# A change to a kernel

A Trainium2 kernel in Tile for eight cores. Each change is traced through the code before it is run; then its result is given, and at the end why.

## The inputs

From the reference program:

~~~python
kernel_name = 'mk_recurrent_d1_jaxref_r8_e9e358'
_drawn_inputs = setup_float32
def setup_float32(seed: int=0):
    np.random.seed(seed)
    _w = jnp.asarray
    def _L0_attn_setup():
        import jax, jax.numpy as jnp
        import numpy as np
        D_MODEL = 128
        NUM_HEADS = 16
        HEAD_DIM = D_MODEL // NUM_HEADS
        WINDOW = 128
        SCALE = HEAD_DIM ** (-0.5)
        key = jax.random.key(0)
        ks = jax.random.split(key, 5)
        B, S = (2, 256)
        x = jax.random.normal(ks[0], (B, S, D_MODEL), dtype=jnp.float32)
        init = lambda k: jax.random.normal(k, (D_MODEL, D_MODEL), dtype=jnp.float32) * D_MODEL ** (-0.5)
        return {'x': x, 'Wq': init(ks[1]), 'Wk': init(ks[2]), 'Wv': init(ks[3]), 'Wo': init(ks[4])}
    _L0_attn_in = _L0_attn_setup()
    def _L0_ffn_setup():
        import jax, jax.numpy as jnp
        import numpy as np
        E, D, F = (8, 128, 512)
        B, S = (4, 256)
        def _layernorm(x, g, b, eps=1e-05):
            mu = jnp.mean(x, axis=-1, keepdims=True)
            var = jnp.var(x, axis=-1, keepdims=True)
            return (x - mu) * jax.lax.rsqrt(var + eps) * g + b
        key = jax.random.key(0)
        ks = jax.random.split(key, 5)
        return {'input_features': jax.random.normal(ks[0], (B, S, D), jnp.float32), 'centroids': jax.random.normal(ks[1], (E, D), jnp.float32) * 0.1, 'ln_g': jnp.ones((E, D), jnp.float32), 'ln_b': jnp.zeros((E, D), jnp.float32), 'w1': jax.random.normal(ks[2], (E, F, D), jnp.float32) * (1.0 / np.sqrt(D).astype(np.float32)), 'b1': jnp.zeros((E, F), jnp.float32), 'w2': jax.random.normal(ks[3], (E, D, F), jnp.float32) * (1.0 / np.sqrt(F).astype(np.float32)), 'b2': jnp.zeros((E, D), jnp.float32)}
    _L0_ffn_in = _L0_ffn_setup()
    _d = {'L0_attn_x': _L0_attn_in['x'], 'L0_attn_Wq': _L0_attn_in['Wq'], 'L0_attn_Wk': _L0_attn_in['Wk'], 'L0_attn_Wv': _L0_attn_in['Wv'], 'L0_attn_Wo': _L0_attn_in['Wo'], 'L0_ffn_centroids': _L0_ffn_in['centroids'], 'L0_ffn_ln_g': _L0_ffn_in['ln_g'], 'L0_ffn_ln_b': _L0_ffn_in['ln_b'], 'L0_ffn_w1': _L0_ffn_in['w1'], 'L0_ffn_b1': _L0_ffn_in['b1'], 'L0_ffn_w2': _L0_ffn_in['w2'], 'L0_ffn_b2': _L0_ffn_in['b2']}
    _x0 = _d['L0_attn_x']
    _d['L0_attn_x'] = jax.random.normal(jax.random.fold_in(jax.random.key(0), 1), (4, 512, 128), dtype=_x0.dtype)
    del _x0
    return _d
def setup_float32(seed=0):
    import zlib
    import numpy as np
    out = dict(_drawn_inputs(seed))
    spreads = {'L0_ffn_ln_g': (1.0, 0.6),
     'L0_ffn_ln_b': (0.0, 0.8),
     'L0_ffn_b1': (0.0, 0.8),
     'L0_ffn_b2': (0.0, 0.8)}
    factors = {}
    for name, (base, spread) in spreads.items():
        noise = np.random.default_rng([zlib.crc32(name.encode()), seed]).standard_normal(out[name].shape)
        drawn = base * np.exp(spread * noise) if base else spread * noise
        out[name] = jnp.asarray(drawn.astype(out[name].dtype))
    for name, factor in factors.items():
        out[name] = (out[name] * factor).astype(out[name].dtype)
    return out
def setup_inputs():
    return {k: jnp.asarray(v).astype(jnp.bfloat16) for k, v in setup_float32(0).items()}
~~~

## The kernel

This version passes the check below.

~~~python
import numpy as np
import ml_dtypes
import concourse.bass as bass
from concourse import mybir
from concourse.libnrt import PhysicalAddress, logical_to_physical_core_id
from concourse.replica_groups import get_dma_mask_from_physical
from concourse.kernels.custom_comms.mesh import tile_mesh_allgather_device
BF = mybir.dt.bfloat16
F32 = mybir.dt.float32
U32 = mybir.dt.uint32
I32 = mybir.dt.int32
ALU = mybir.AluOpType
ACTF = mybir.ActivationFunctionType
AX = mybir.AxisListType
EPS = 1e-5
SCALE = 8.0 ** -0.5
BIG = 1e30
CAP = 64
SAFE = 64.0
GROUPS = [list(range(8))]
def input_shard_spec():
    all8 = ("core_a", "core_b", "hbm")
    return {
        "L0_attn_x": (("core_a", "core_b"), None, None),
        "L0_ffn_ln_g": (all8, None),
        "L0_ffn_ln_b": (all8, None),
        "L0_ffn_w1": (all8, None, None),
        "L0_ffn_b1": (all8, None),
        "L0_ffn_w2": (all8, None, None),
    }
def kernel(tc, ins, outs):
    nc = tc.nc
    x = ins["L0_attn_x"]
    out = outs[0]
    eye = np.eye(128, dtype=np.float32)
    k_np = np.zeros((128, 476), np.float32)
    k_np[:, 0:128] = eye
    k_np[:, 128:256] = eye[::-1]
    for p in range(128):
        k_np[p, 256 + (p // 8) % 4] = 1.0
    k_np[:, 260:268] = np.arange(8)
    k_np[:, 268:284] = np.tile(256 * np.arange(8), 2)
    k_np[:, 332:460] = np.triu(np.ones((128, 128)))
    for p in range(128):
        k_np[p, 460 + p // 8] = 1.0
    s_row = (256 * np.arange(8)[:, None] + np.arange(1, CAP + 1)[None, :]).reshape(1, 512)
    s_np = np.zeros((128, 644), np.float32)
    s_np[:, 0:512] = s_row
    s_np[:, 512:516] = s_row.reshape(4, 128).T
    s_np[:, 516:644] = eye
    c_s = nc.inline_tensor(s_np.astype(np.float16), name="c_slots")
    c_k = nc.inline_tensor(k_np.astype(ml_dtypes.bfloat16), name="c_const")
    nc.scalar.preload_act_table_set("natural_log_exp_and_others")
    with (
        tc.tile_pool(name="sb", bufs=1) as sb,
        tc.tile_pool(name="wp", bufs=10) as wkp,
        tc.tile_pool(name="wh", bufs=4) as wkh,
        tc.psum_pool(name="ps", bufs=1) as ps,
    ):
        def pair(tag, shape, dt, name):
            return ps.tile(shape, dt, name=name, tag=tag)
        def bank(tag, shape, dt, name):
            return ps.tile(shape, dt, name=name, tag=tag)
        x4 = sb.tile([128, 4, 128], BF, name="x4")
        nc.sync.dma_start(out=x4[:], in_=x[0].rearrange("(k p) d -> p k d", p=128))
        cid = sb.tile([128, 476], BF, name="cid")
        nc.scalar.dma_start(out=cid[:], in_=c_k[:, :])
        ident = cid[:, 0:128]
        base = cid[:, 268:284]
        tri = cid[:, 332:460]
        heads = cid[:, 460:476]
        wnat = sb.tile([128, 4, 128], BF, name="wnat")
        nc.sync.dma_start(out=wnat[:, 1, :], in_=ins["L0_attn_Wk"][:, :])
        nc.scalar.dma_start(out=wnat[:, 0, :], in_=ins["L0_attn_Wq"][:, :])
        w1n = sb.tile([128, 4, 128], BF, name="w1n")
        nc.sync.dma_start(out=w1n[:].rearrange("p c d -> p (c d)"), in_=ins["L0_ffn_w1"][0].rearrange("(p c) d -> p (c d)", c=4))
        w2n = sb.tile([128, 512], BF, name="w2n")
        nc.scalar.dma_start(out=w2n[:], in_=ins["L0_ffn_w2"][0])
        nc.sync.dma_start(out=wnat[:, 2, :], in_=ins["L0_attn_Wv"][:, :])
        nc.sync.dma_start(out=wnat[:, 3, :], in_=ins["L0_attn_Wo"][:, :])
        F16 = mybir.dt.float16
        kc = sb.tile([128, 644], F16, name="kc")
        nc.sync.dma_start(out=kc[:], in_=c_s[:, :])
        keys = kc[:, 0:512]
        gb = sb.tile([128, 2], BF, name="gb")
        nc.gpsimd.dma_start(out=gb[:, 0:1], in_=ins["L0_ffn_ln_g"][0].rearrange("(p o) -> p o", o=1))
        nc.gpsimd.dma_start(out=gb[:, 1:2], in_=ins["L0_ffn_ln_b"][0].rearrange("(p o) -> p o", o=1))
        b1r = sb.tile([128, 512], BF, name="b1r")
        nc.vector.memset(b1r[:], 0.0)
        nc.gpsimd.dma_start(out=b1r[0:1, :], in_=ins["L0_ffn_b1"][:, :])
        cent = sb.tile([128, 128], BF, name="cent")
        nc.vector.memset(cent[:], 0.0)
        nc.gpsimd.dma_start(out=cent[0:8, :], in_=ins["L0_ffn_centroids"][:, :])
        b2n = sb.tile([128, 128], BF, name="b2n")
        nc.vector.memset(b2n[:], 0.0)
        nc.gpsimd.dma_start(out=b2n[0:8, :], in_=ins["L0_ffn_b2"][:, :])
        E = mybir.EngineType
        order = tc.manual_schedule(engines={E.PE, E.Activation, E.DVE, E.Pool})
        order.__enter__()
        zeros = sb.tile([128, 512], BF, name="zeros")
        nc.vector.memset(zeros[:], 0.0)
        warm = bank("y", [128, 512], F32, "warm")
        for i in range(7):
            nc.tensor.matmul(warm[:], lhsT=zeros[:, 0:128], rhs=zeros[:], start=True, stop=True, skip_group_check=True)
        vh = nc.vector.partition_id() % 2
        sh = nc.sync.partition_id() % 2
        xe = sb.tile([128, 256], BF, name="xe")
        nc.sync.dma_start(out=xe[0:64, :], in_=x[0][bass.ds(sh * 384, 128), :].rearrange("(p t) d -> p (t d)", t=2))
        nc.sync.dma_start(out=xe[64:128, :], in_=x[0][bass.ds(sh * 128 + 128, 128), :].rearrange("(p t) d -> p (t d)", t=2))
        ones = sb.tile([128, 128], BF, name="ones")
        nc.vector.memset(ones[:], 1.0)
        on128 = sb.tile([128, 128], BF, name="on128")
        nc.vector.memset(on128[:], 1.0 / 128.0)
        vaug = sb.tile([128, 3, 16, 9], BF, name="vaug")
        nc.vector.memset(vaug[:, :, :, 8:9], 1.0)
        every = sb.tile([128, 7, 256], BF, name="every")
        nc.vector.memset(every[:], 0.0)
        xa = x4[:, bass.ds(vh * 3, 1), :].rearrange("p o d -> p (o d)")
        xb_ = x4[:, bass.ds(vh + 1, 1), :].rearrange("p o d -> p (o d)")
        xc = x4[:, bass.ds(2 - vh, 1), :].rearrange("p o d -> p (o d)")
        xs = [xa, xb_, xc]
        st = sb.tile([128, 3, 6], F32, name="st")
        mv = sb.tile([128, 3, 2], F32, name="mv")
        vv = sb.tile([128, 5], F32, name="vv")
        rr = sb.tile([128, 5], F32, name="rr")
        half = sb.tile([128, 3], F32, name="half")
        nc.vector.memset(half[:, 0:1], -0.5)
        nc.vector.memset(half[:, 1:3], 0.5)
        z = sb.tile([128, 3, 128], BF, name="z")
        zr = sb.tile([128, 384], BF, name="zr")
        zw = pair("c", [128, 1024], F32, "zw")
        zps = zw[:, 0:512].bitcast(BF)
        wf = zw[:, 512:1024]
        wt = sb.tile([128, 3, 128], BF, name="wt")
        aps = pair("b", [128, 2048], BF, "aps")
        cf = sb.tile([128, 12], F32, name="cf")
        ij = sb.tile([128, 128], BF, name="ij")
        kT = sb.tile([128, 384], BF, name="kT")
        qb = sb.tile([128, 256], BF, name="qb")
        qm = sb.tile([128, 4, 256], BF, name="qm")
        w1t = sb.tile([128, 512], BF, name="w1t")
        wsend1 = sb.tile([128, 512], BF, name="wsend1")
        wsend2 = sb.tile([128, 512], BF, name="wsend2")
        def normal(b, r):
            nc.vector.tensor_scalar(out=z[:, b, :], in0=xs[b], scalar1=mv[:, b, 0:1], scalar2=rr[:, r:r + 1], op0=ALU.subtract, op1=ALU.mult)
        gbf = sb.tile([128, 2], F32, name="gbf")
        nc.gpsimd.tensor_copy(gbf[:], gb[:])
        gn = sb.tile([128, 1], F32, name="gn")
        nc.gpsimd.tensor_scalar(out=gn[:], in0=gbf[:, 1:2], scalar1=gbf[:, 0:1], scalar2=1.0 / 128.0, op0=ALU.subtract, op1=ALU.mult)
        mone = sb.tile([128, 256], BF, name="mone")
        nc.gpsimd.affine_select(out=mone[:, 128:256], in_=ones[:], pattern=[[1, 128]], base=0, channel_multiplier=-1, compare_op=ALU.is_ge, fill=0.0)
        nc.gpsimd.affine_select(out=mone[:, 0:128], in_=ones[:], pattern=[[-1, 128]], base=0, channel_multiplier=1, compare_op=ALU.is_ge, fill=0.0)
        wgt = sb.tile([128, 2, 128], BF, name="wgt")
        nc.gpsimd.memset(wgt[:], 0.0)
        fold = sb.tile([128, 128], BF, name="fold")
        nc.gpsimd.tensor_scalar(out=fold[:], in0=ident, scalar1=gbf[:, 0:1], scalar2=gn[:], op0=ALU.mult, op1=ALU.add)
        for i in range(2):
            nc.tensor.transpose(aps[:, i * 128:(i + 1) * 128], wnat[:, i, :], ident)
        wps = pair("a", [128, 2048], BF, "wps")
        for c in range(4):
            nc.tensor.transpose(wps[:, c * 128:(c + 1) * 128], w1n[:, c, :], ident)
        for b in range(2):
            nc.vector.bn_stats(st[:, b, :], xs[b])
        for b in range(2):
            nc.vector.bn_aggr(mv[:, b, :], st[:, b, :])
        nc.vector.tensor_scalar_add(vv[:, 0:2], mv[:, 0:2, 1], EPS)
        nc.vector.tensor_scalar(out=vv[:, 2:4], in0=mv[:, 0:2, 1], scalar1=1.0 + EPS, scalar2=EPS + EPS * EPS, op0=ALU.mult, op1=ALU.add)
        nc.scalar.activation(rr[:, 0:4], vv[:, 0:4], ACTF.Ln)
        nc.scalar.activation(rr[:, 0:4], rr[:, 0:4], ACTF.Exp, scale=-0.5)
        nc.scalar.preload_act_table_set("exp_and_others")
        nc.vector.tensor_copy(ij[:], cid[:, bass.ds(vh * 128, 128)])
        nc.vector.tensor_copy(cf[:], cid[:, 256:268])
        normal(0, 0)
        normal(1, 1)
        for b in range(2):
            nc.tensor.transpose(zps[:, b * 128:(b + 1) * 128], z[:, b, :], ij[:])
        nc.vector.tensor_copy(wt[:, 0:2, :].rearrange("p a b -> p (a b)"), aps[:, 0:256])
        nc.vector.bn_stats(st[:, 2, :], xs[2])
        for b in range(2):
            nc.tensor.transpose(aps[:, 512 + b * 128:640 + b * 128], z[:, b, :], ident)
        nc.tensor.transpose(aps[:, 768:896], cent[:], ident)
        nc.tensor.transpose(aps[:, 256:384], wnat[:, 2, :], ident)
        w2v = w2n[:].rearrange("d (p c) -> d c p", c=4)
        nc.vector.tensor_copy(zr[:, 0:256], zps[:, 0:256])
        nc.vector.bn_aggr(mv[:, 2, :], st[:, 2, :])
        zn = sb.tile([128, 256], BF, name="zn")
        nc.vector.tensor_copy(zn[:], aps[:, 512:768])
        nc.vector.tensor_scalar_add(vv[:, 4:5], mv[:, 2, 1:2], EPS)
        nc.gpsimd.tensor_tensor(out=rr[:, 4:5], in0=vv[:, 4:5], in1=half[:, 0:1], op=ALU.pow)
        rat = sb.tile([128, 2], F32, name="rat")
        centT = sb.tile([128, 8], BF, name="centT")
        nc.vector.tensor_copy(centT[:], aps[:, 768:776])
        qps = bank("o", [128, 512], F32, "qps")
        kps = bank("y", [128, 512], F32, "kps")
        nc.tensor.matmul(qps[:, 0:256], lhsT=wt[:, 0, :], rhs=zr[:, 0:256], start=True, stop=True)
        nc.tensor.matmul(kps[:, 0:256], lhsT=wt[:, 1, :], rhs=zr[:, 0:256], start=True, stop=True)
        nc.scalar.copy(w1t[:], wps[:, 0:512])
        nc.vector.tensor_scalar(out=qm[:, 0, :], in0=qps[:, 0:256], scalar1=cf[:, 0:1], scalar2=None, op0=ALU.mult)
        nc.scalar.copy(kT[:, 0:256], kps[:, 0:256])
        nc.tensor.matmul(wf, lhsT=fold[:], rhs=w1t[:], start=True, stop=False)
        nc.tensor.matmul(wf.rearrange("d (c p) -> d c p", c=4), lhsT=on128[:], rhs=b1r[:].rearrange("o (p c) -> o c p", c=4), start=False, stop=True)
        nc.scalar.copy(wsend1[:], wf)
        normal(2, 4)
        nc.vector.tensor_copy(qb[:], qps[:, 0:256])
        wot = sb.tile([128, 128], BF, name="wot")
        sqk = sb.tile([128, 384], BF, name="sqk")
        sqq = sb.tile([128, 256], BF, name="sqq")
        def qmask(m):
            nc.vector.tensor_scalar(out=qm[:, m, :], in0=qb[:], scalar1=cf[:, m:m + 1], scalar2=None, op0=ALU.mult)
        def squares_k():
            nc.vector.tensor_tensor(out=sqk[:], in0=kT[:], in1=kT[:], op=ALU.mult)
        wall1 = sb.tile([128, 8, 512], BF, name="wall1")
        wall2 = sb.tile([128, 8, 512], BF, name="wall2")
        coll = tc.collective(replica_groups=GROUPS, shared_outs=[wall1[:], wall2[:]], sems=2)
        cw = coll.__enter__()
        def send1():
            return cw.remote_dma_broadcast_einops(wall1[:], wsend1[:], remote_sem=cw.sems[0], repeat="R p f -> S p R f")
        def send2(i1):
            i2 = cw.remote_dma_broadcast_einops(wall2[:], wsend2[:], remote_sem=cw.sems[1], repeat="R p f -> S p R f")
            cw.wait_inc(cw.sems[0], i1, acquire=[wall1[:]])
            cw.wait_inc(cw.sems[1], i2, acquire=[wall2[:]])
            coll.__exit__(None, None, None)
        opened = []
        def pv(P, gi, c0, kb, qb, h):
            nc.tensor.matmul(ops[:, qb * 144 + h * 9:qb * 144 + h * 9 + 9], lhsT=P[:, gi, c0:c0 + 128], rhs=vaug[:, kb, h, :],
                             start=not opened, stop=False, skip_group_check=True)
            opened.append(1)
        def keep_ge(ap, sign, n):
            nc.gpsimd.affine_select(out=ap, in_=ap, pattern=[[0, n], [-sign, 128]], base=0, channel_multiplier=sign,
                                    compare_op=ALU.is_ge, fill=0.0)
        def less_max(S, gi, c0, qb, h, nm):
            nc.tensor.matmul(S[:, gi, c0:c0 + 128], lhsT=nm[:, qb, h:h + 1].to_broadcast([128, 128]), rhs=ident, start=False, stop=True, skip_group_check=True)
        class Unit:
            def __init__(self, kind, gp, m=None):
                self.kind, self.gp, self.m = kind, gp, m
                self.heads = (lambda gi, mm: 4 * (2 * gp + gi) + mm)
            def mm(self, tag, nm=None):
                S = self.S = pair(tag, [128, 2, 512], F32, "S")
                gp, m = self.gp, self.m
                kw = dict(stop=(nm is None), skip_group_check=True)
                if self.kind == "ab":
                    for kb in range(2):
                        for gi in range(2):
                            r = slice(32 * (2 * gp + gi), 32 * (2 * gp + gi) + 32)
                            nc.tensor.matmul(S[:, gi, kb * 256:kb * 256 + 256], lhsT=kT[r, kb * 128:kb * 128 + 128], rhs=qm[r, m, :], start=True, **kw)
                            for qb_ in range(2 if nm is not None else 0):
                                less_max(S, gi, kb * 256 + qb_ * 128, qb_, self.heads(gi, m), nm)
                else:
                    for m in range(4):
                        for gi in range(2):
                            r = slice(32 * (2 * gp + gi), 32 * (2 * gp + gi) + 32)
                            nc.tensor.matmul(S[:, gi, m * 128:m * 128 + 128], lhsT=kT[r, 256:384], rhs=qm[r, m, 128:256], start=True, **kw)
                            if nm is not None:
                                less_max(S, gi, m * 128, 1, self.heads(gi, m), nm)
            def exp(self):
                self.P = wkp.tile([128, 2, 512], BF, name="P")
                nc.scalar.activation(self.P[:], self.S[:], ACTF.Exp, scale=SCALE)
            def mask(self, dve=False):
                P = self.P
                if dve:
                    nc.vector.tensor_tensor(out=P[:, :, 128:384], in0=P[:, :, 128:384], in1=mone[:].unsqueeze(1).to_broadcast([128, 2, 256]), op=ALU.mult)
                    return
                if self.kind == "ab":
                    keep_ge(P[:, :, 128:256], 1, 2)
                    keep_ge(P[:, :, 256:384], -1, 2)
                else:
                    keep_ge(P[:].rearrange("p g (m q) -> p (g m) q", m=4), -1, 8)
            def pv(self):
                P = self.P
                for gi in range(2):
                    if self.kind == "ab":
                        h = self.heads(gi, self.m)
                        pv(P, gi, 0, 0, 0, h)
                        pv(P, gi, 384, 1, 1, h)
                        pv(P, gi, 128, 0, 1, h)
                        pv(P, gi, 256, 1, 0, h)
                    else:
                        for m in range(4):
                            pv(P, gi, m * 128, 2, 1, self.heads(gi, m))
            def all(self, tag, nm):
                self.mm(tag, nm)
                self.exp()
                self.mask()
                self.pv()
        bad = sb.tile([128, 4], F32, name="bad")
        bmax = sb.tile([1, 2], F32, name="bmax")
        badb = sb.tile([128, 2], BF, name="badb")
        flag = sb.tile([1, 1], I32, name="flag")
        def squares_q():
            nc.vector.tensor_tensor(out=sqq[:], in0=qb[:], in1=qb[:], op=ALU.mult)
        def bound_mm(aff):
            for i, src in enumerate([sqk[:, 0:128], sqk[:, 128:256], sqk[:, 256:384], sqq[:, 0:128], sqq[:, 128:256]]):
                nc.tensor.matmul(aff[:, 16 * i:16 + 16 * i], lhsT=src, rhs=heads, start=True, stop=True, skip_group_check=True)
        def bound(aff):
            nc.vector.tensor_reduce(out=bad[:, 0:1], in_=aff[:, 0:48], op=ALU.max, axis=AX.X)
            nc.vector.tensor_reduce(out=bad[:, 1:2], in_=aff[:, 48:80], op=ALU.max, axis=AX.X)
        def overflow():
            nc.vector.scalar_tensor_tensor(out=pos[:], in0=mif[:], scalar=-256.0, in1=key[:], op0=ALU.mult, op1=ALU.add)
            nc.vector.tensor_reduce(out=bad[:, 2:3], in_=pos[:], op=ALU.max, axis=AX.X)
            nc.vector.tensor_scalar(out=bad[:, 3:4], in0=bad[:, 2:3], scalar1=CAP + 0.5, scalar2=1e15, op0=ALU.is_gt, op1=ALU.mult)
            nc.vector.tensor_scalar(out=badb[:], in0=bad[:, 0:2], scalar1=bad[:, 3:4], scalar2=None, op0=ALU.add)
        def late_mm():
            lps = pair("a", [128, 1024], F32, "lps")
            bound_mm(lps)
            for b in range(2):
                nc.tensor.matmul(lps[:, 256 + b * 128:384 + b * 128], lhsT=wgt[:, b, :], rhs=ident, start=True, stop=True, skip_group_check=True)
                nc.tensor.matmul(lps[:, 512 + b * 128:640 + b * 128], lhsT=keyh[:, b:b + 1].to_broadcast([128, 128]), rhs=kc[:, 516:644], start=True, stop=True, skip_group_check=True)
            return lps
        def late2_mm():
            for b in range(2):
                nc.tensor.matmul(sps[:, 512 + b * 128:640 + b * 128], lhsT=badb[:, b:b + 1].to_broadcast([128, 128]), rhs=ident, start=True, stop=True, skip_group_check=True)
        def vproj():
            vps = bank("o", [128, 512], F32, "vps")
            for b in range(3):
                nc.tensor.matmul(vps[:, b * 128:(b + 1) * 128], lhsT=zr[:, b * 128:(b + 1) * 128], rhs=wt[:, 2, :], start=True, stop=True)
            nc.tensor.matmul(vps[:, 384:512], lhsT=wt[:, 1, :], rhs=zr[:, 256:384], start=True, stop=True)
            return vps
        def vcopy(vps):
            nc.scalar.copy(vaug[:, :, :, 0:8], vps[:, 0:384].rearrange("p (b h c) -> p b h c", b=3, h=16))
        mx = sb.tile([128, 2, 8], F32, name="mx")
        mi = sb.tile([128, 2, 8], U32, name="mi")
        al = sb.tile([128, 2], F32, name="al")
        mif = sb.tile([128, 2], F32, name="mif")
        oneh = sb.tile([128, 2, 8], BF, name="oneh")
        wgT = sb.tile([128, 256], BF, name="wgT")
        ra = sb.tile([128, 2], F32, name="ra")
        u1 = sb.tile([128, 2, 128], BF, name="u1")
        posm = sb.tile([128, 2, 8], F32, name="posm")
        key = sb.tile([128, 2], F32, name="key")
        pos = sb.tile([128, 2], F32, name="pos")
        sel = sb.tile([128, 2, 8, 64], BF, name="sel")
        selT = sb.tile([128, 4, 256], BF, name="selT")
        keyh = sb.tile([128, 2], F16, name="keyh")
        krow = sb.tile([128, 256], F16, name="krow")
        kcol = sb.tile([128, 4], F32, name="kcol")
        nc.gpsimd.tensor_copy(kcol[:], kc[:, 512:516])
        usl = sb.tile([128, 512], BF, name="usl")
        iota8 = cf[:, 4:12].unsqueeze(1).to_broadcast([128, 2, 8])
        def aff_mm():
            aff = bank("y", [128, 512], F32, "aff")
            for b in range(2):
                nc.tensor.matmul(aff[:, b * 8:(b + 1) * 8], lhsT=zn[:, b * 128:(b + 1) * 128], rhs=centT[:], start=True, stop=True)
            return aff
        def route1(aff):
            nc.tensor.matmul(aff[:, 16:32], lhsT=ident, rhs=base, start=True, stop=False, skip_group_check=True)
            nc.tensor.matmul(aff[:, 16:24], lhsT=tri, rhs=oneh[:, 0, :], start=False, stop=True, skip_group_check=True)
            nc.tensor.matmul(aff[:, 24:32], lhsT=ones[:], rhs=oneh[:, 0, :], start=False, stop=False, skip_group_check=True)
            nc.tensor.matmul(aff[:, 24:32], lhsT=tri, rhs=oneh[:, 1, :], start=False, stop=True, skip_group_check=True)
        def route2(aff):
            nc.vector.tensor_tensor(out=posm[:], in0=aff[:, 16:32].rearrange("p (b e) -> p b e", b=2), in1=oneh[:], op=ALU.mult)
            nc.vector.tensor_reduce(out=key[:], in_=posm[:], op=ALU.max, axis=AX.X)
        def route4():
            for b in range(2):
                nc.vector.tensor_scalar(out=sel[:, b].rearrange("p e s -> p (e s)"), in0=keys, scalar1=key[:, b:b + 1], scalar2=None, op0=ALU.is_equal)
        def slots_mm():
            for b in range(2):
                nc.tensor.matmul(ups[:], lhsT=u1[:, b, :], rhs=sel[:, b].rearrange("p e s -> p (e s)"), start=(b == 0), stop=(b == 1))
        def slots(ups):
            nc.vector.tensor_copy(usl[:], ups[:])
        def selt(*slices):
            for q in slices:
                nc.vector.tensor_scalar(out=selT[:, q], in0=krow[:], scalar1=kcol[:, q:q + 1], scalar2=None, op0=ALU.is_equal)
        def expert1(hp, c):
                for e in range(8):
                    nc.tensor.matmul(hp[:, e * 64:(e + 1) * 64], lhsT=wall1[:, e, c * 128:(c + 1) * 128], rhs=usl[:, e * 64:(e + 1) * 64], start=True, stop=True)
        def relu(hp):
            hT = wkh.tile([128, 512], BF, name="hT")
            nc.vector.tensor_scalar_max(hT[:], hp[:, 0:512], 0.0)
            return hT
        def expert2(hT, c):
                for e in range(8):
                    o = 64 * (e % 2)
                    nc.tensor.matmul(yacc[o:o + 64, e // 2, :], lhsT=hT[:, e * 64:(e + 1) * 64], rhs=wall2[:, e, c * 128:(c + 1) * 128],
                                     start=(c == 0 and e < 2), stop=False, skip_group_check=True)
        rl = sb.tile([128, 2, 16], F32, name="rl")
        on = sb.tile([128, 2, 16, 8], BF, name="on")
        oT = sb.tile([128, 256], BF, name="oT")
        ysl = sb.tile([128, 4, 128], BF, name="ysl")
        th = sb.tile([128, 256], F32, name="th")
        w = sb.tile([128, 256], F32, name="w")
        gt = sb.tile([128, 256], BF, name="gt")
        res = sb.tile([128, 256], BF, name="res")
        def normalize():
            nc.vector.reciprocal(rl[:], ov[:, :, :, 8])
            nc.vector.tensor_tensor(out=on[:], in0=ov[:, :, :, 0:8], in1=rl[:].unsqueeze(3).to_broadcast([128, 2, 16, 8]), op=ALU.mult)
        def mix():
            otps = pair("b", [128, 2048], BF, "otps")
            for b in range(2):
                nc.tensor.transpose(otps[:, b * 128:(b + 1) * 128], on[:, b].rearrange("p h c -> p (h c)"), ij[:])
            nc.vector.tensor_copy(oT[:], otps[:, 0:256])
        def spin(n):
            for i in range(n):
                nc.tensor.matmul(ops[:, 384:512], lhsT=zeros[:, 0:128], rhs=zeros[:, 0:128], start=False, stop=False, skip_group_check=True)
        def zero(t):
            nc.tensor.matmul(t, lhsT=zeros[:, 0:128], rhs=zeros[:], start=True, stop=True, skip_group_check=True)
        def y_mm():
            for t in range(2):
                y = yps[:, t * 128:(t + 1) * 128]
                nc.tensor.matmul(y, lhsT=zn[:, t:256:2], rhs=ident, start=(t == 0), stop=False, skip_group_check=True)
                nc.tensor.matmul(y, lhsT=wgT[:, t:256:2], rhs=b2n[:], start=False, stop=False, skip_group_check=True)
        def y_late():
            for t in range(2):
                y = yps[:, t * 128:(t + 1) * 128]
                for q in range(4):
                    nc.tensor.matmul(y, lhsT=selT[:, q, t:256:2], rhs=ysl[:, q, :], start=False, stop=(q == 3), skip_group_check=True)
        def gate():
            nc.scalar.activation(th[:], yps[:, 0:256], ACTF.Tanh, scale=0.5)
            nc.vector.scalar_tensor_tensor(out=w[:], in0=th[:], scalar=1.0, in1=yps[:, 0:256], op0=ALU.add, op1=ALU.mult)
        def project():
            for t in range(2):
                nc.tensor.matmul(sps[:, t * 128:(t + 1) * 128], lhsT=oT[:, t:256:2], rhs=wot[:], start=True, stop=True)
        def combine():
            nc.vector.scalar_tensor_tensor(out=gt[:], in0=sps[:, 0:256], scalar=0.5, in1=w[:], op0=ALU.mult, op1=ALU.mult)
            nc.vector.tensor_tensor(out=res[:], in0=gt[:], in1=xe[:], op=ALU.add)
        U = [Unit("ab", 0, 0), Unit("ab", 1, 0), Unit("ab", 0, 1), Unit("ab", 1, 1), Unit("ab", 0, 2), Unit("ab", 0, 3),
             Unit("c", 0), Unit("c", 1), Unit("ab", 1, 2), Unit("ab", 1, 3)]
        i1 = send1()
        nc.gpsimd.tensor_tensor(out=rat[:], in0=vv[:, 0:2], in1=half[:, 1:3], op=ALU.pow)
        nc.gpsimd.tensor_tensor(out=rat[:], in0=rat[:], in1=rr[:, 2:4], op=ALU.mult)
        U[0].mm("a")
        U[0].exp()
        aff = aff_mm()
        nc.tensor.transpose(aps[:, 896:1024], z[:, 2, :], ij[:])
        for c in range(4):
            nc.tensor.transpose(aps[:, 1024 + c * 128:1152 + c * 128], w2v[:, c, :], ident)
        U[1].mm("c")
        for b in range(2):
            nc.vector.max(mx[:, b, :], aff[:, b * 8:(b + 1) * 8])
        nc.scalar.activation(al[:], mx[:, :, 0], ACTF.Tanh, scale=0.5)
        U[1].exp()
        for b in range(2):
            nc.vector.max_index(mi[:, b, :], mx[:, b, :], aff[:, b * 8:(b + 1) * 8])
        nc.vector.tensor_copy(zr[:, 256:384], aps[:, 896:1024])
        nc.vector.tensor_copy(mif[:], mi[:, :, 0])
        nc.vector.tensor_copy(wt[:, 2, :], aps[:, 256:384])
        nc.vector.tensor_tensor(out=oneh[:], in0=iota8, in1=mif[:].unsqueeze(2).to_broadcast([128, 2, 8]), op=ALU.is_equal)
        qmask(1)
        nc.vector.tensor_copy(wsend2[:], aps[:, 1024:1536])
        nc.gpsimd.tensor_scalar(out=al[:], in0=al[:], scalar1=0.5, scalar2=0.5, op0=ALU.mult, op1=ALU.add)
        nc.gpsimd.tensor_tensor(out=ra[:], in0=rat[:], in1=al[:], op=ALU.mult)
        def gated(b, eng):
            eng.tensor_scalar(out=u1[:, b, :], in0=z[:, b, :], scalar1=ra[:, b:b + 1], scalar2=al[:, b:b + 1], op0=ALU.mult, op1=ALU.add)
        gated(0, nc.gpsimd)
        send2(i1)
        U[0].mask()
        vps = vproj()
        vcopy(vps)
        route1(aff)
        U[2].mm("b")
        U[2].exp()
        route2(aff)
        U[3].mm("a")
        U[3].exp()
        route4()
        gated(1, nc.vector)
        nc.vector.tensor_copy(kT[:, 256:384], vps[:, 384:512])
        nc.gpsimd.tensor_tensor(out=wgt[:, :, 0:8], in0=oneh[:], in1=al[:].unsqueeze(2).to_broadcast([128, 2, 8]), op=ALU.mult)
        nc.gpsimd.tensor_copy(keyh[:], key[:])
        U[1].mask()
        ups = bank("y", [128, 512], F32, "ups")
        qmask(2)
        qmask(3)
        for i in range(2):
            zero(ups[:])
        slots_mm()
        U[4].mm("c")
        U[4].exp()
        U[5].mm("b")
        U[5].exp()
        slots(ups)
        squares_k()
        squares_q()
        ops = bank("o", [128, 512], F32, "ops")
        ov = ops[:, 0:288].rearrange("p (b h c) -> p b h c", b=2, h=16)
        U[0].pv()
        U[2].mask()
        U[3].mask()
        U[4].mask()
        U[5].mask()
        h0 = bank("y", [128, 512], F32, "hp")
        expert1(h0, 0)
        t0 = relu(h0)
        lps = late_mm()
        nc.vector.tensor_copy(wgT[:], lps[:, 256:512])
        nc.vector.tensor_copy(krow[:], lps[:, 512:768])
        bound(lps)
        U[1].pv()
        U[2].pv()
        U[6].mm("c")
        U[6].exp()
        h2 = bank("y", [128, 512], F32, "hp")
        expert1(h2, 2)
        t2 = relu(h2)
        U[3].pv()
        U[7].mm("b")
        U[7].exp()
        h1 = pair("a", [128, 1024], F32, "hp")
        expert1(h1, 1)
        t1 = relu(h1)
        U[6].mask()
        U[7].mask()
        U[4].pv()
        U[8].mm("c")
        U[8].exp()
        yacc = bank("y", [128, 4, 128], F32, "yacc")
        expert2(t0, 0)
        expert2(t2, 2)
        U[9].mm("b")
        U[9].exp()
        U[8].mask()
        h3 = pair("a", [128, 1024], F32, "hp")
        expert1(h3, 3)
        overflow()
        selt(0, 1)
        t3 = relu(h3)
        expert2(t1, 1)
        U[5].pv()
        U[6].pv()
        expert2(t3, 3)
        selt(2)
        U[9].mask(dve=True)
        selt(3)
        yps = pair("c", [128, 1024], F32, "yps")
        nc.scalar.copy(ysl[:], yacc[:])
        for i in range(7, 10):
            U[i].pv()
        sps = pair("a", [128, 1024], F32, "sps")
        late2_mm()
        wops = sps[:, 768:1024].bitcast(BF)
        nc.tensor.transpose(wops[:, 0:128], wnat[:, 3, :], ident)
        nc.scalar.copy(wot[:], wops[:, 0:128])
        y_mm()
        normalize()
        nc.vector.tensor_reduce(out=bmax[:], in_=sps[0:1, 512:768].rearrange("o (i t) -> o i t", i=2), op=ALU.max, axis=AX.X)
        nc.vector.tensor_scalar(out=flag[:], in0=bmax[:, 0:1], scalar1=bmax[:, 1:2], scalar2=(SAFE / SCALE) ** 2, op0=ALU.mult, op1=ALU.is_gt)
        y_late()
        mix()
        gate()
        project()
        rv = nc.values_load(flag[0:1, 0:1], engines=(E.PE, E.Activation, E.DVE, E.Pool), min_val=0, max_val=1)
        with tc.If(rv > 0) as cond:
            nl = sb.tile([128, 128], BF, name="nl")
            nu = sb.tile([128, 128], BF, name="nu")
            na = sb.tile([128, 128], BF, name="na")
            cz = sb.tile([128, 128], BF, name="cz")
            nc.gpsimd.memset(cz[:], 0.0)
            nc.gpsimd.memset(na[:], -BIG)
            nc.gpsimd.affine_select(out=nl[:], in_=cz[:], pattern=[[-1, 128]], base=0, channel_multiplier=1, compare_op=ALU.is_ge, fill=-BIG)
            nc.gpsimd.affine_select(out=nu[:], in_=cz[:], pattern=[[1, 128]], base=0, channel_multiplier=-1, compare_op=ALU.is_ge, fill=-BIG)
            mm = sb.tile([128, 2, 16], F32, name="mm")
            nm = sb.tile([128, 2, 16], BF, name="nm")
            mk = dict(skip_group_check=True)
            for h in range(16):
                m, r = h % 4, slice(32 * (h // 4), 32 * (h // 4) + 32)
                S = pair("b", [128, 2, 512], F32, "S")
                nc.tensor.matmul(S[:, 0, 256:384], lhsT=ident, rhs=na[:], start=True, stop=True, **mk)
                nc.tensor.matmul(S[:, 0, 0:256], lhsT=qm[r, m, 0:128], rhs=kT[r, 0:256], start=True, stop=False, **mk)
                nc.tensor.matmul(S[:, 0, 128:256], lhsT=ident, rhs=nl[:], start=False, stop=True, **mk)
                nc.tensor.matmul(S[:, 1, 0:384], lhsT=qm[r, m, 128:256], rhs=kT[r, 0:384], start=True, stop=False, **mk)
                nc.tensor.matmul(S[:, 1, 0:128], lhsT=ident, rhs=nu[:], start=False, stop=False, **mk)
                nc.tensor.matmul(S[:, 1, 256:384], lhsT=ident, rhs=nl[:], start=False, stop=True, **mk)
                nc.vector.tensor_reduce(out=mm[:, :, h], in_=S[:, :, 0:384], op=ALU.max, axis=AX.X)
            nc.vector.tensor_scalar(out=nm[:], in0=mm[:], scalar1=-1.0, scalar2=None, op0=ALU.mult)
            zero(ops[:])
            for m in range(4):
                for gp in range(2):
                    Unit("ab", gp, m).all("b", nm)
            for gp in range(2):
                Unit("c", gp).all("b", nm)
            normalize()
            mix()
            project()
            lost = sb.tile([128, 2, 8], BF, name="lost")
            full = sb.tile([128, 2], F32, name="full")
            nc.vector.tensor_scalar(out=full[:], in0=pos[:], scalar1=CAP + 0.5, scalar2=None, op0=ALU.is_gt)
            nc.vector.tensor_tensor(out=lost[:], in0=oneh[:], in1=full[:].unsqueeze(2).to_broadcast([128, 2, 8]), op=ALU.mult)
            tp2 = pair("b", [128, 2048], BF, "tp2")
            for b in range(2):
                nc.tensor.transpose(tp2[:, b * 128:(b + 1) * 128], u1[:, b, :], ident)
                nc.tensor.transpose(tp2[0:8, 256 + b * 128:384 + b * 128], lost[:, b, :], ident)
            uT = sb.tile([128, 256], BF, name="uT")
            ng = sb.tile([128, 256], BF, name="ng")
            nc.vector.tensor_copy(uT[:], tp2[:, 0:256])
            nc.vector.memset(ng[:], 0.0)
            nc.vector.tensor_scalar(out=ng[0:8, :], in0=tp2[0:8, 256:512], scalar1=BIG, scalar2=BIG, op0=ALU.mult, op1=ALU.subtract)
            for e in range(8):
                H = pair("b", [128, 4, 256], F32, "H")
                for c in range(4):
                    nc.tensor.matmul(H[:, c, :], lhsT=ident[:, e:e + 1].to_broadcast([128, 128]), rhs=ng[:], start=True, stop=False)
                    nc.tensor.matmul(H[:, c, :], lhsT=wall1[:, e, c * 128:(c + 1) * 128], rhs=uT[:], start=False, stop=True)
                hL = wkp.tile([128, 4, 256], BF, name="P")
                nc.vector.tensor_scalar_max(hL[:], H[:], 0.0)
                for c in range(4):
                    for t in range(2):
                        nc.tensor.matmul(yps[:, t * 128:(t + 1) * 128], lhsT=hL[:, c, t:256:2], rhs=wall2[:, e, c * 128:(c + 1) * 128],
                                         start=False, stop=False, skip_group_check=True)
            gate()
            combine()
        with cond.Else():
            combine()
        order.__exit__(None, None, None)
        with tc.collective(replica_groups=GROUPS, shared_outs=[every[:]], sems=1, stream="out") as cc_:
            recv = cc_.sems[0]
            for arm in tc.SwitchCoreId([mybir.EngineType.Pool], n=512):
                rank = arm.logical % 8
                dst = PhysicalAddress.from_phys(
                    logical_to_physical_core_id(arm.logical - rank, arm.node_id_4), node_id=arm.node_id_4)
                if rank != 0:
                    mask = get_dma_mask_from_physical(arm.pa.phys, dst.phys)
                    for b in range(2):
                        d = 64 * (b ^ (rank & 1))
                        cc_.remote_dma(every[d:d + 64, rank - 1, :], res[64 * b:64 * b + 64, :], remote_sem=recv, dma_engine_mask=mask,
                                       pid=dst.pnc, routing_id=dst.rid)
                else:
                    cc_.wait_entry_barrier(synchronizes=[every[:]])
                    n_inc = 0
                    for r in range(1, 8):
                        src = logical_to_physical_core_id(arm.logical + r, arm.node_id_4)
                        n_inc += 2 * bin(get_dma_mask_from_physical(src, arm.pa.phys)).count("1")
                    cc_.wait_inc(recv, n_inc, acquire=[every[:]])
        orow = out[:, :, :].rearrange("a s d -> (a s) d").rearrange("(k p t) d -> p k (t d)", p=128, t=2)
        nc.scalar.dma_start(out=orow[:, 0, :], in_=res[:])
        nc.sync.dma_start(out=orow[:, 1:8, :], in_=every[:])
~~~

## The check

Each version is built for the chip and then run in the instruction-level simulator with its race detector on. The run must end, and the outputs must be finite and agree with the reference within bounds. A version can fail by a data race, a semaphore race, a deadlock, NaN or inf, wrong values, a read of memory that it has not written, or a refusal by the build. The simulator fills memory that was never written with NaN and refuses most reads of bytes that still belong to an earlier tile. Tile gives a tile its slot at its first write; tiles of one tag take their slots in the order in which the code first writes them, while other ready work may be reordered; a deadlock over slots is found when the kernel is built.

## Change 1, to the kernel above

~~~diff
--- before.py
+++ after.py
@@ -284,7 +284,7 @@
                 self.pv()
         bad = sb.tile([128, 4], F32, name="bad")
         bmax = sb.tile([1, 2], F32, name="bmax")
-        badb = sb.tile([128, 2], BF, name="badb")
+        badb = sb.tile([128, 2], F32, name="badb")
         flag = sb.tile([1, 1], I32, name="flag")
         def squares_q():
             nc.vector.tensor_tensor(out=sqq[:], in0=qb[:], in1=qb[:], op=ALU.mult)
@@ -299,6 +299,9 @@
             nc.vector.tensor_reduce(out=bad[:, 2:3], in_=pos[:], op=ALU.max, axis=AX.X)
             nc.vector.tensor_scalar(out=bad[:, 3:4], in0=bad[:, 2:3], scalar1=CAP + 0.5, scalar2=1e15, op0=ALU.is_gt, op1=ALU.mult)
             nc.vector.tensor_scalar(out=badb[:], in0=bad[:, 0:2], scalar1=bad[:, 3:4], scalar2=None, op0=ALU.add)
+        def check():
+            nc.gpsimd.tensor_reduce(out=bmax[:], in_=badb[:], op=ALU.max, axis=AX.C)
+            nc.gpsimd.tensor_scalar(out=flag[:], in0=bmax[:, 0:1], scalar1=bmax[:, 1:2], scalar2=(SAFE / SCALE) ** 2, op0=ALU.mult, op1=ALU.is_gt)
         def late_mm():
             lps = pair("a", [128, 1024], F32, "lps")
             bound_mm(lps)
@@ -306,9 +309,6 @@
                 nc.tensor.matmul(lps[:, 256 + b * 128:384 + b * 128], lhsT=wgt[:, b, :], rhs=ident, start=True, stop=True, skip_group_check=True)
                 nc.tensor.matmul(lps[:, 512 + b * 128:640 + b * 128], lhsT=keyh[:, b:b + 1].to_broadcast([128, 128]), rhs=kc[:, 516:644], start=True, stop=True, skip_group_check=True)
             return lps
-        def late2_mm():
-            for b in range(2):
-                nc.tensor.matmul(sps[:, 512 + b * 128:640 + b * 128], lhsT=badb[:, b:b + 1].to_broadcast([128, 128]), rhs=ident, start=True, stop=True, skip_group_check=True)
         def vproj():
             vps = bank("o", [128, 512], F32, "vps")
             for b in range(3):
@@ -504,19 +504,20 @@
         U[8].exp()
         yacc = bank("y", [128, 4, 128], F32, "yacc")
         expert2(t0, 0)
-        expert2(t2, 2)
+        h3 = pair("a", [128, 1024], F32, "hp")
+        expert1(h3, 3)
         U[9].mm("b")
         U[9].exp()
         U[8].mask()
-        h3 = pair("a", [128, 1024], F32, "hp")
-        expert1(h3, 3)
         overflow()
+        check()
+        t3 = relu(h3)
         selt(0, 1)
-        t3 = relu(h3)
+        expert2(t2, 2)
         expert2(t1, 1)
+        expert2(t3, 3)
         U[5].pv()
         U[6].pv()
-        expert2(t3, 3)
         selt(2)
         U[9].mask(dve=True)
         selt(3)
@@ -525,14 +526,11 @@
         for i in range(7, 10):
             U[i].pv()
         sps = pair("a", [128, 1024], F32, "sps")
-        late2_mm()
         wops = sps[:, 768:1024].bitcast(BF)
         nc.tensor.transpose(wops[:, 0:128], wnat[:, 3, :], ident)
         nc.scalar.copy(wot[:], wops[:, 0:128])
         y_mm()
         normalize()
-        nc.vector.tensor_reduce(out=bmax[:], in_=sps[0:1, 512:768].rearrange("o (i t) -> o i t", i=2), op=ALU.max, axis=AX.X)
-        nc.vector.tensor_scalar(out=flag[:], in0=bmax[:, 0:1], scalar1=bmax[:, 1:2], scalar2=(SAFE / SCALE) ** 2, op0=ALU.mult, op1=ALU.is_gt)
         y_late()
         mix()
         gate()
~~~

### Trace

1. The hunks, in order.
   - `badb` [128, 2] goes from BF to F32 in pool `sb`, 8 bytes a partition instead of 4.
   - `check()` is new: a Pool `tensor_reduce` over `AX.C` from `badb` to `bmax` [1, 2], then a Pool `tensor_scalar` to `flag` [1, 1] I32.
   - `late2_mm` is removed (two matmuls into `sps[:, 512:768]`).
   - `h3` (tag "a") and `expert1(h3, 3)` move before `U[9].mm("b")`. `t3 = relu(h3)` moves before `selt(0, 1)`. `expert2(t2, 2)`, `(t1, 1)` and `(t3, 3)` now run together before `U[5].pv()`.
   - The `late2_mm()` call and the two DVE lines that made `bmax` and `flag` go.

2. Are the new Pool operands legal? `badb`, `bmax` and `flag` come from `sb`, so all are SBUF and Pool touches no PSUM. The Trainium skill's GPSIMD page names partition-axis reduction as work for this engine and gives a measured `tensor_reduce` along that axis. Reducing 128 partitions of [128, 2] gives [1, 2], the shape of `bmax`. The `tensor_scalar` takes a [1, 1] input and a [1, 1] pointer, both F32 on partition 0, with an immediate of (64·8^0.5)² = 32768. This is legal on the printed facts; the engine's exact op list for I32 output is not printed.

3. Is `badb` complete before it is read? `bound(lps)` writes `bad[:, 0:1]` from `aff[:, 0:48]` and `bad[:, 1:2]` from `aff[:, 48:80]`. `overflow()` writes columns 2 and 3, then all of `badb`. `check()` follows in the code, so the DVE-to-Pool dependency is tracked by Tile. Every one of the 128 rows is written.

4. Can the second Pool op read stale `bmax`? The GPSIMD page warns that consecutive Pool instructions do not order different cores. The pair `bmax` write, `bmax` read is a declared tile dependency, and this kernel leaves semaphores to Tile; `manual_schedule` fixes order on the engines and the tile accesses remain visible. No raw instruction bypasses the tracking.

5. Does the flag keep its meaning? The old path broadcast each `badb` column through the identity and took a maximum over 128 values on row 0. The new path takes the same maximum over partitions: column 0 for keys, column 1 for queries. An overflow adds 1e15 to both, the product is 1e30, finite in F32 and above 32768. F32 drops one rounding. A borderline value could move the flag either way; a raised flag would only choose the exact fallback branch.

6. Who else used `sps[:, 512:768]`? `combine()` reads 0:256, `project()` writes 0:256, and `wops` is 768:1024 bitcast. The removed reduction was the only reader of 512:768. The first write of `sps` is now the transpose into `wops`, which waits for `h3` to be released by `relu(h3)`; that line is earlier.

7. Does the order of tag "a" close a cycle? The first writes go `h1`, `h3`, `sps`. `expert1(h3, 3)` waits for `relu(h1)`, which on DVE stands before `overflow()` and needs only `expert1(h1, 1)`, earlier on PE. `U[9].mm("b")` needs `U[7].exp()`, already ahead on Activation. `relu(h3)` needs `expert1(h3, 3)`, which PE reaches without any later DVE line. Pool runs `U[8].mask()`, then waits for `overflow()`; neither needs a later Pool line. No cycle.

8. Do the `hT` slots and `yacc` survive? `wkh` has 4 buffers for `t0`, `t2`, `t1`, `t3`, so none is reused. `expert2(t0, 0)` is still first: e=0 starts partitions 0 to 63, e=1 starts 64 to 127, and each clears its quadrants of the bank. For e=2 the bits at columns 128:256 are clear and it overwrites; e=7 does likewise at 384:512. Then chunks 2, 1 and 3 add, 4 per block in all. PE write order is issue order per the PSUM page. `ysl` copies after `expert2(t3, 3)`. `h2` freed tag "y" by `relu(h2)`, as `t0`'s product already needed.

9. Do `U[5].pv()` and `U[6].pv()` lose anything by moving later? They write `ops` in bank "o", opened by `U[0].pv()`; `P` has 10 buffers for 10 units. `normalize()` remains after units 7 to 9. Nothing else enters that bank.

10. `values_load` reads `flag` after Pool's write, a tracked dependency. The riskiest new access is the `AX.C` reduction with its dependent `tensor_scalar`; the declared `bmax` tile closes its order, and SBUF placement with the [1, 2] shape supports its legality. No fault follows, so the forecast is a pass, with leftover doubt on the builder's view of the Pool ops.

Verdict before the run: it passes the check (chance of passing: 84 in 100).

### Result

The version passed the check.

## Why change 1 passed

A near version read memory that it had not written, or went out of bounds:

~~~text
concourse.bass_interp.WorkerFailure: Worker process crashed during simulation: 2 (exit code 1), 3 (exit code 1), 4 (exit code 1), 5 (exit code 1), 6 (exit code 1), 7 (exit code 1), 8 (exit code 1)
Worker 2 raised RuntimeError: Attempt to read data for sbuf tensor badb_251 (id: 53) accessed memory that's uninitialized
(The other workers' errors are in this exception's `raised`, and on stderr.)
~~~

From that version to this one:

~~~diff
--- before.py
+++ after.py
@@ -510,6 +510,6 @@
         U[9].exp()
         U[8].mask()
+        overflow()
         check()
-        overflow()
         t3 = relu(h3)
         selt(0, 1)
~~~

The easiest place to break was the feed of the new Pool reduction. `check()` runs `nc.gpsimd.tensor_reduce(out=bmax[:], in_=badb[:], op=ALU.max, axis=AX.C)`, and the only writer of `badb` is the last line of `overflow()`, on DVE. Here `overflow()` is called directly before `check()`, so the read comes after a recorded write and Tile orders Pool behind DVE.

The near version differs only in those two calls: `check()` stood first. Tile takes dependencies from the accesses as the code makes them, so a read traced before any write has no producer to wait for. The message names exactly that tile: `badb_251`, "accessed memory that's uninitialized".

The rest holds too. `bad[:, 0:2]` is filled by `bound(lps)`, `mif` and `key` come from earlier lines, and `overflow()` writes `pos` itself in its first line. `bmax` and `flag` are SBUF tiles, as Pool needs. The removed `late2_mm` had one reader, the removed DVE reduction of `sps[0:1, 512:768]`. In `yacc`, `expert2(t0, 0)` still goes first and alone carries `start`, and the chunks still come in the order 0, 2, 1, 3, so the sum is unchanged; only their place among the other PE lines moves. `h3` still follows `relu(h1)`.

The trace in hindsight. The forecast was right. Step 3 decided it: it found the writer of `badb` and saw that `check()` follows `overflow()`, the very order that the near version reverses. Step 7 is false in "The first writes go `h1`, `h3`, `sps`": tag "a" is first written by `wps`, then `U[0]`, `U[3]`, `lps`, and only then `h1`, `h3`, `sps`; the conclusion stands, since those come before the change. Step 9 is too broad in "Nothing else enters that bank": the fallback branch also writes `ops`, by `zero(ops[:])` and its own units, but only after the first `normalize()`, so its conclusion stands. Steps 2 and 10 left the Pool operations' legality partly open; the run settles that the build accepts the `AX.C` reduction and the I32 `flag`. Step 4 rests on Tile tracking `bmax` between two Pool instructions; only partition 0 of `bmax` is written and read, and chip behaviour was not run.

To carry over. When a check moves to another engine and reads a tile made by a helper function, find where each helper is called and confirm that the writer's call stands before the reader's, since Tile orders a read only behind writes already made in the code.
